# A change to a kernel

A Trainium2 kernel in raw Bass. Each change is traced through the code before it is run; then its result is given, and at the end why.

## The inputs

From the reference program:

~~~python
kernel_name = 'mk_prb_d1_jaxref_r8_3a9162'
~~~

The reference program's inputs, by name, type and shape:

~~~text
L0_attn_x: float32 [8, 512, 128]
L0_attn_norm_w: float32 [128]
L0_attn_in_proj_w: float32 [512, 128]
L0_attn_conv_w: float32 [256, 1, 4]
L0_attn_conv_b: float32 [256]
L0_attn_x_proj_w: float32 [40, 256]
L0_attn_dt_proj_w: float32 [256, 8]
L0_attn_dt_proj_b: float32 [256]
L0_attn_A_log: float32 [256, 16]
L0_attn_D_param: float32 [256]
L0_attn_out_proj_w: float32 [128, 256]
L0_ffn_w_router: float32 [8, 128]
L0_ffn_w_gate: float32 [8, 128, 352]
L0_ffn_w_up: float32 [8, 128, 352]
L0_ffn_w_down: float32 [8, 352, 128]
~~~

## The kernel

This version passes the check below. Parts that the changes do not touch are left out, as marked.

~~~python
import numpy as np
import concourse.bass as bass
from concourse import mybir
from contextlib import ExitStack
FP32 = mybir.dt.float32
FP16 = mybir.dt.float16
# ... lines 7 to 13 stand in the diff
    HW = H + 2
    TT = T // P
    NT = NB * TT
# ... lines 17 to 23 stand in the diff
    FS = F // NF
    FW = F - (NF - 1) * FS
    FN = [FS] * (NF - 1) + [FW]
    NJ = 72
# ... lines 28 to 30 left out
    NW = 4
# ... lines 32 to 34 left out
    RMS_EPS = float(np.finfo(np.float32).eps)
    ST_ROOT, ST_NORM = 6, 13
# ... lines 37 to 40 left out
    with ctx:
        def sb(name, shape, dt=FP32):
            return ctx.enter_context(nc.sbuf_tensor(name, shape, dt))
        def sem(name):
            return ctx.enter_context(nc.semaphore(name))
        id_sb = sb("id_sb", [P, P])
        rank_sb = sb("rank_sb", [P, E])
        nw_sb = sb("nw_sb", [P, 1])
        wk_sb = sb("wk_sb", [P, K, C])
        wz_sb = sb("wz_sb", [P, C])
        cb_sb = sb("cb_sb", [P, NH])
        xp_sb = sb("xp_sb", [P, NH, R + 2 * S])
        dtw_full = sb("dtw_sb", [2 * S + R, C])
        dtw_sb = dtw_full[2 * S:2 * S + R, :]
        dd_sb = sb("dd_sb", [P, NH, P])
        dtb_sb = sb("dtb_sb", [P, NH])
# ... lines 57 to 77 left out
        which = sb("which", [P, NJ])
# ... lines 79 to 106 left out
        u_sb = [sb(f"u_sb{i}", [P, NH, T]) for i in range(3)]
        zs_sb = sb("zs_sb", [P, NH, T])
        delta = [sb(f"delta{i}", [P, NH, T]) for i in range(2)]
        du = [sb(f"du{i}", [P, NH, T]) for i in range(2)]
        bct_full = sb("bct_full", [P, T])
        bct = bct_full[0:2 * S + R, :]
        du_t = sb("du_t", [P, 2, T])
        sign_sb = sb("sign_sb", [P, 3])
        cbh_sb = sb("cbh_sb", [P, NH])
        bc_sb = [sb(f"bc_sb{i}", [P, TT, 2 * S]) for i in range(2)]
        sp_m = sb("sp_m", [P, NH, T])
        sp_y = sb("sp_y", [P, NH, T])
        sp_e = sb("sp_e", [P, NH, T])
        sp_d = sb("sp_d", [P, NH, T])
        dbu = [sb(f"dbu{i}", [P, NH, T]) for i in range(2)]
        dbuT = [v[:, :, :].rearrange("p h t -> p (h t)").rearrange("p (t c) -> p t c", c=C) for v in dbu]
        duT = du_t[:, :, :].rearrange("p h t -> p (h t)").rearrange("p (t c) -> p t c", c=C)
        da = [sb(f"da{i}", [P, NH, T]) for i in range(ND)]
        h_sb = [sb(f"h_sb{i}", [P, NH, T]) for i in range(2)]
        g_sb = sb("g_sb", [P, NH, T])
        by_time = lambda v: v[:, :, :].rearrange("p h t -> p (h t)").rearrange("p (t c) -> p t c", c=C)
        y_sb, y_end = by_time(g_sb), by_time(delta[0])
        b_ring = [xn_all[:, :, :].rearrange("p n h -> p (n h)")[:, i * CH * T:(i + 1) * CH * T].rearrange("p (s t) -> p s t", t=T)
# ... lines 130 to 137 stand in the diff
        count = wgu_sb[2][:, NT * E:NT * E + E]
        tkey = wgu_sb[0][0:1, 0:NJ * E].rearrange("p (j e) -> p j e", e=E)
        red4 = wgu_sb[1][:, 512:512 + NT * 4].rearrange("p (n e) -> p n e", e=4)
        red2 = wgu_sb[1][:, 640:640 + NT * 2].rearrange("p (n e) -> p n e", e=2)
# ... lines 142 to 148 left out
        yg = [pair(xh_flat[:, i * 2 * T:(i + 1) * 2 * T]) for i in range(3)]
# ... lines 150 to 152 left out
        assert NH * C == T and K == TT
        bank = [ctx.enter_context(nc.psum_tensor(f"bank{i}", [P, 512], FP32)) for i in range(8)]
        DBU = bank[0:2]
        XD = bank[5]
        HT = [bank[2 + q][:, :].rearrange("p (a c) -> p a c", a=2) for q in range(2)]
        YB = bank[2:4]
        FB = bank[4:6]
        GB, UB = bank[6], bank[7]
# ... lines 161 to 167 stand in the diff
                   exp_rt x_pad acc_w g_mm u_mm bct_rdy dbu_p row_mm dbu_0 b_st b_in0 b_in1 c_in0 c_in1
                   br_mm dbu_rdy da_rdy h_rdy p_rdy acc_mm y_out dd_rdy xc_mm x_th x_half u_rdy v_mm
                   v_out bc_mm bc_rdy z_mm z_rdy z_one o_ev sp_exp sp_ln sp_rem sp_w sp_sum z_th delta_rdy du_rdy
                   dut_mm dut_rdy yb_mm g_rdy o_mm o_rdy o_out""".split()
# ... lines 172 to 230 left out
        own = [delta[1][:, 0:2, :], du[1][:, 0:2, :], g_sb[:, 0:2, :], u_sb[2][:, 0:2, :]]
        def turned(b):
            return b in (0, NB - 2, NB - 1)
# ... lines 234 to 240 stand in the diff
            for i, (n0, n1) in enumerate(XP):
                if i == 1:
                    sp.wait_ge(s["in_first"], FIRST)
                sp.dma_start(x_sb[:, n0:n1, :], x_v[:, n0:n1, :]).then_inc(s[f"in_x{i}"], 16)
            for dst, src_of in ((dtw_sb, dt_proj), (wr_sb[:, :], w_router), (xp_sb[:, :, :], x_proj),
                                (a_sb[:, :, :], a_log), (rank_sb[:, :], rank8), (before_sb[:, :], before), (tri_sb[:, :, :], tri),
                                (lanes_sb[:, :], lanes), (lanes16_sb[:, :], lanes16), (d_sb[:, :], d_par), (wo_sb[:, :, :], w_out)):
                sp.dma_start(dst, src_of).then_inc(s["in_rest"], 16)
            def rows_kept(i):
                sp.wait_ge(s["xn_w"], (i + 1) * NT // 2)
                sp.wait_ge(s["wt_set"], 2)
                n = NT // 2
                sp.dma_start(xn_rows[bass.ds(i * n * P, n * P), :].rearrange("(n p) h -> p n h", p=P),
                             xn_all[:, i * n:(i + 1) * n, :]).then_inc(s[f"xn_o{i}"], 16)
            def store(j):
                wait(sp, "ys_rdy", j + 1)
                sp.dma_start(y_slots[bass.ds(j * P, P), :], ys[j % 2][:, :]).then_inc(s[f"ys_out{j % 2}"], 16)
            def weights(j):
                wait(sp, "dn_mm", j - NW + 1)
                i = j % NW
                e = sp.value_load(texp[0:1, bass.ds(j, 1)], min_val=0, max_val=E - 1)
                sp.dma_start(wgu_sb[i][:, :], w_gu[bass.ds(e, 1), :, :].rearrange("a p f -> p (a f)")).then_inc(s[f"w_in{i}"], 16)
                sp.dma_start(wd_sb[i][:, :, :].rearrange("p c h -> p (c h)"),
                             w_dn[bass.ds(e, 1), :, :].rearrange("a p f -> p (a f)")).then_inc(s[f"w_in{i}"], 16)
            sp.wait_ge(s["ones"], 1)
            def rows_out(b):
                sp.wait_ge(s["bct_rdy"], b + 1)
                sp.dma_start(b_rows[bass.ds(b * 2 * S, 2 * S), :], bct_full[0:2 * S, :]).then_inc(s["b_st"], 16)
            def rows_in(b, c):
                if c == 0:
                    sp.wait_ge(s["b_st"], 16 * (b + 1))
                m = (b - 1) * (S // CH) + c
                wait(sp, "dbu_p", pooled_before(S + CH * (m - 1)))
                sp.dma_start(b_ring[c % 2], b_rows[bass.ds(b * 2 * S + c * CH, CH), :].rearrange("(a s) t -> a (s t)", a=1).to_broadcast([P, CH * T])).then_inc(s[f"b_in{c % 2}"], 16)
            def spread_rows(dst, row, n):
                src_of = b_rows[bass.ds(row, n), :].rearrange("(a s) t -> a (s t)", a=1).to_broadcast([P, n * T])
                return sp.dma_start(dst, src_of)
            def out_rows_in(b, c):
                wait(sp, "p_rdy", 2 * S * b + 2 * CH * (c - 1) if b else 0)
                spread_rows(c_ring[c % 2], b * 2 * S + S + c * CH, CH).then_inc(s[f"c_in{c % 2}"], 16)
# ... lines 281 to 287 stand in the diff
                    out_rows_in(b, 1 + k // 4)
                if b < NB - 1:
                    if k == 4:
# ... lines 291 to 309 left out
            sp.wait_ge(s["xh_pe"], 4)
            out_rows_in(0, 2)
            rows_out(1)
            sp.wait_ge(s["xh_pe"], NB)
# ... lines 314 to 316 left out
            sp.wait_ge(s["acc_w"], NB)
            sp.wait_ge(s["xn_o0"], 16)
            rows_in(1, 0)
            sp.wait_ge(s["xn_o1"], 16)
            rows_in(1, 1)
            out_rows_in(1, 0)
            sp.wait_ge(s["texp_rdy"], 1)
# ... lines 324 to 328 left out
            for b in (5, 0, 1, 2, 6, 3, 4):
                if b in (5, 6):
                    sp.wait_ge(s["o_rdy"], b + 1)
                elif b in SUMMED:
                    sp.wait_ge(s["comb"], b + 1)
                else:
                    sp.wait_ge(s[f"both{b}"], 16 * TT)
                sp.dma_start(out_v[:, b * TT:(b + 1) * TT, :], acc[:, b * TT:(b + 1) * TT, :]).then_inc(s["o_out"], 16)
            for i in range(2):
                wait(sp, "o_rdy", NB + i)
                n = (NB - 1) * TT + 2 * i
                sp.dma_start(out_v[:, n:n + 2, :], acc[:, n:n + 2, :]).then_inc(s["o_out"], 16)
            sp.wait_ge(s["o_out"], 16 * (NB + 1))
        def raise_sum(eng, ops, b, hf):
            eng.wait_ge(s["sp_exp"], 2 * b + hf + 1)
            ops.tensor_tensor(sp_m[:, hf, :], sp_m[:, hf, :], sp_y[:, hf, :], ALU.add).then_inc(s["sp_sum"], 1)
        def correct(eng, ops, b, hf):
            eng.wait_ge(s["sp_corr"], b)
            eng.wait_ge(s["sp_sum"], 2 * b + hf + 1)
            ops.tensor_tensor(sp_m[:, hf, :], sp_m[:, hf, :], sp_e[:, hf, :], ALU.subtract).then_inc(s["sp_rem"], 1)
        def remainder(eng, ops, b, halves=(0, 1)):
            for hf in halves:
                raise_sum(eng, ops, b, hf)
            for hf in halves:
                correct(eng, ops, b, hf)
        def softplus(eng, ops, b, q, halves=(0, 1)):
            eng.wait_ge(s["sp_ln"], b + 2)
# ... lines 356 to 358 left out
            for hf in halves:
                eng.wait_ge(s["sp_rem"], 2 * b + hf + 1)
                ops.tensor_tensor(delta[q][:, hf, :], sp_d[:, hf, :], sp_m[:, hf, :], ALU.add).then_inc(s["delta_rdy"], 1)
        def input_scale(eng, ops, b, q, halves=(0, 1)):
            if b == 2:
                eng.wait_ge(s["dut_mm"], 2)
            for hf in halves:
                eng.wait_ge(s["delta_rdy"], 2 * b + hf + 1)
# ... lines 367 to 374 stand in the diff
                act.wait_ge(s["st"], n)
                nc.scalar.activation(both[1][:, :, sl], both[0][:, :, sl], ACT.Sqrt).then_inc(s["rms_rt"], 1)
            def xh_out(b):
                act.wait_ge(s["xh_pe"], b + 1)
                nc.scalar.activation(xhT[:, b, K - 1:], XHB[:, :], ACT.Copy).then_inc(s["xhT_c"], 1)
            def totals_out():
                act.wait_ge(s["tot_mm"], 1)
                nc.scalar.activation(totc[:, :], LGB[:, 0:2], ACT.Copy).then_inc(s["tot_out"], 1)
            def ranks_out():
                act.wait_ge(s["rk_mm"], 1)
                nc.scalar.activation(wgu_sb[2][:, 0:NT * E + E], LGB[:, 0:NT * E + E], ACT.Copy).then_inc(s["rk_out"], 1)
# ... lines 386 to 392 stand in the diff
                i = IN_SBUF.index(n)
                for hf in range(NH):
                    if i >= ND:
# ... lines 396 to 398 left out
                    nc.scalar.activation(da_of(n)[:, hf, :], delta[b % 2][:, hf, :], ACT.Exp,
                                         scale=a_sb[:, hf, k:k + 1]).then_inc(s["da_rdy"], 1)
            def decay_bank(n, hf):
# ... lines 402 to 408 left out
                nc.scalar.activation(bank_of(b, m)[:, :], delta[b % 2][:, hf, :], ACT.Exp,
                                     scale=a_sb[:, hf, k:k + 1]).then_inc(s["da_rdy"], 1)
            def scaled(n):
# ... lines 412 to 421 left out
                for t in range(TT):
                    last = nc.scalar.activation(dbuT[k % 2][:, t, :], duT[:, t, :], ACT.Copy,
                                                scale=bc_sb[q][:, t, k:k + 1])
                last.then_inc(s["dbuT_a"], 1)
            def input_turned(i):
                if i == 1:
                    act.wait_ge(s["o_rdy"], 5)
                for c in range(2):
                    act.wait_ge(s["dut_mm"], 2 * i + c + 1)
                    at = bank[2 + c] if i == 0 else FB[1 - c]
                    nc.scalar.activation(duT[:, 2 * c:2 * c + 2, :], at[:, :].rearrange("p (a c) -> p a c", a=2),
                                         ACT.Copy).then_inc(s["dut_rdy"], 1)
# ... lines 434 to 536 left out
            def z_gate(b, k):
# ... lines 538 to 548 left out
                nc.scalar.activation(zs_sb[:, hf, :], z_bank(b)[:, :], ACT.Tanh, scale=0.5).then_inc(s["z_th"], 1)
                if 0 < b < 6:
                    act.wait_ge(s["z_th"], 2 * b + i + 1)
                    nc.scalar.activation(zs_sb[:, hf, :], zs_sb[:, hf, :], ACT.Identity, bias=sign_sb[:, 0:1]).then_inc(s["z_one"], 1)
            def projected(b):
                act.wait_ge(s["o_mm"], b + 1)
                act.wait_ge(s["z_rdy"], 2 * b + 3)
                nc.scalar.activation(du_t[:, 1, :], FB[0][:, :], ACT.Copy).then_inc(s["o_ev"], 1)
            def y_evac(b):
                last = (b + 1) * S if b < NB - 1 else (NB - 1) * S + TURNED + 1
                for i in range(2):
                    wait(act, "acc_mm", 2 * last - 1 + i)
                    at = y_sb if b < NB - 1 else y_end
                    nc.scalar.activation(at[:, 2 * i:2 * i + 2, :], HT[i], ACT.Copy).then_inc(s["y_out"], 1)
            def slots_out(j):
                act.wait_ge(s["xt_mm"], j + 1)
                wait(act, "u_mm", j - 1)
                nc.scalar.activation(xT[j % 2][:, :], XD[:, 0:P], ACT.Copy).then_inc(s["xt_rdy"], 1)
# ... lines 567 to 569 left out
                nc.scalar.activation(wts[:, j:j + 1], at[:, H + 1:H + 2], ACT.Identity, bias=at[:, H:H + 1],
                                     scale=second[:, j:j + 1]).then_inc(s["wt_rdy"], 1)
            def gate_out(j):
                act.wait_ge(s["g_mm"], j + 1)
                wait(act, "ga_rdy", j)
                nc.scalar.activation(th[:, :], GB[0:FW, 0:NF * P], ACT.Tanh, scale=0.5).then_inc(s["th_rdy"], 1)
            def out_out(j):
# ... lines 577 to 579 left out
                nc.scalar.activation(ys[j % 2][:, :], XD[:, P:P + H], ACT.Copy, scale=wts[:, j:j + 1]).then_inc(s["ys_rdy"], 1)
            def silu(c, hf):
                act.wait_ge(s["xc_mm"], 2 * c + hf + 1)
                if hf == 0:
                    act.wait_ge(s["in_late"], 32)
                nc.scalar.activation(u_sb[c % 3][:, hf, :], FB[hf][:, :], ACT.Silu,
                                     bias=cb_sb[:, hf:hf + 1]).then_inc(s["u_rdy"], 1)
            def half_tanh(c, hf):
# ... lines 588 to 592 left out
                nc.scalar.activation(at, FB[0][:, :], ACT.Tanh, scale=0.5,
                                     bias=cbh_sb[:, hf:hf + 1]).then_inc(s["x_th"], 1)
                act.wait_ge(s["x_th"], 2 * (c - 1) + hf + 1)
                nc.scalar.activation(at, at, ACT.Identity, scale=0.5, bias=sign_sb[:, 2:3]).then_inc(s["x_half"], 1)
            def rows(c):
                act.wait_ge(s["br_mm"], c + 1)
                wait(act, "b_st", 16 * c)
                nc.scalar.activation(bct, FB[0][0:2 * S + R, :], ACT.Copy).then_inc(s["bct_rdy"], 1)
            def magnitudes(c, hf):
# ... lines 602 to 604 left out
                at = FB[0 if c else hf]
                if c:
                    nc.scalar.activation(sp_m[:, hf, :], at[:, :], ACT.Relu, bias=dtb_sb[:, hf:hf + 1])
                nc.scalar.activation(sp_y[:, hf, :], at[:, :], ACT.Abs, bias=dtb_sb[:, hf:hf + 1]).then_inc(s["v_out"], 1)
            def vanishing(c, hf):
                act.wait_ge(s["v_out"], 2 * c + hf + 1)
                nc.scalar.activation(sp_y[:, hf, :], sp_y[:, hf, :], ACT.Exp, scale=-1.0).then_inc(s["sp_exp"], 1)
            def rounded(c):
                act.wait_ge(s["sp_exp"], 2 * c + 2)
                nc.scalar.activation(sp_d[:, :, :], sp_y[:, :, :], ACT.Identity, bias=sign_sb[:, 0:1]).then_inc(s["sp_w"], 1)
            def corrected(c):
                act.wait_ge(s["sp_w"], c)
                nc.scalar.activation(sp_e[:, :, :], sp_d[:, :, :], ACT.Identity, bias=sign_sb[:, 1:2]).then_inc(s["sp_corr"], 1)
            def logarithm(c):
                act.wait_ge(s["sp_corr"], c)
                nc.scalar.activation(sp_d[:, :, :], sp_d[:, :, :], ACT.Ln).then_inc(s["sp_ln"], 1)
            def columns(c):
                act.wait_ge(s["bc_mm"], 1 + max(c - 5, 0))
# ... lines 623 to 630 stand in the diff
            act.wait_ge(s["in_rest"], REST)
            nc.scalar.activation(a_sb[:, :, :], a_sb[:, :, :], ACT.Exp).then_inc(s["a_ready"], 1)
            rows(0)
            xh_out(1)
# ... lines 635 to 647 stand in the diff
            half_tanh(1, 0)
            input_turned(0)
            scaled(1)
            decay(1)
            xh_out(3)
            for k in range(S):
                step0(k)
            for b in range(1, NB):
                for k in range(S):
# ... lines 657 to 665 stand in the diff
            for i, v in enumerate((1.0, -1.0, 0.5)):
# ... lines 667 to 685 stand in the diff
            nc.gpsimd.tensor_scalar(wo_sb[:, :, :], wo_sb[:, :, :], 0.5, 1.0, ALU.mult, ALU.mult).then_inc(s["w_scaled"], 1)
            for hf in range(NH):
                nc.gpsimd.tensor_scalar(dd_sb[:, hf, :], id_sb[:, :], d_sb[:, hf:hf + 1], 1.0, ALU.mult, ALU.mult).then_inc(s["dd_rdy"], 1)
            for b in range(NB):
                pool.wait_ge(s["xh_w"], b * TT + TT)
# ... lines 691 to 698 left out
            def tree(dst, v, t4, t2, op):
                rt(nc.gpsimd.tensor_tensor(t4, v[:, :, 0:4], v[:, :, 4:8], op))
                rt(nc.gpsimd.tensor_tensor(t2, t4[:, :, 0:2], t4[:, :, 2:4], op))
                rt(nc.gpsimd.tensor_tensor(dst, t2[:, :, 0], t2[:, :, 1], op))
            pool.wait_ge(s["oh_out"], 1)
            nc.gpsimd.tensor_tensor(sel[:, :, :], oh1, oh2, ALU.add).then_inc(s["sel_rdy"], 1)
            rt(nc.gpsimd.tensor_tensor(kk[:, :], m2[:, :], m1[:, :], ALU.subtract))
            nc.gpsimd.tensor_tensor(kk[:, :], kk[:, :], irms[:, :], ALU.mult).then_inc(s["top_rdy"], 1)
# ... lines 707 to 709 left out
            pool.wait_ge(s["ones"], 6)
            e0, e1 = [v[:, E:] for v in ends]
            rt(nc.gpsimd.tensor_scalar(tiles[:, :], count, 63.5, 1.0 / P, ALU.add, ALU.mult))
# ... lines 713 to 718 left out
            rt(nc.gpsimd.tensor_tensor(base[:, :], e1, tiles[:, :], ALU.subtract))
            rt(nc.gpsimd.tensor_scalar(base[:, :], base[:, :], float(P), 0.0, ALU.mult, ALU.add))
            rt(nc.gpsimd.tensor_tensor(rank, rank, base[:, :].unsqueeze(1).to_broadcast([P, NT, E]), ALU.add))
            for c, oh in enumerate((oh1, oh2)):
                rt(nc.gpsimd.tensor_tensor(key, oh, rank, ALU.mult))
# ... lines 724 to 745 left out
            def scaled(n):
# ... lines 747 to 753 left out
                nc.gpsimd.tensor_tensor(dbu[k % 2][:, :, :], du[b % 2][:, :, :],
                                        b_ring[c % 2][:, k % CH, :].unsqueeze(1).to_broadcast([P, NH, T]),
                                        ALU.mult).then_inc(s["dbu_p"], 1)
# ... lines 757 to 770 left out
            def gate_z(b, i):
                hf = 1 - i
                pool.wait_ge(s["z_one"], 2 * b - 1 + i)
                nc.gpsimd.tensor_tensor(zs_sb[:, hf, :], zs_sb[:, hf, :], du_t[:, hf, :], ALU.mult).then_inc(s["z_rdy"], 1)
# ... lines 775 to 830 left out
        def _(dve):
            cnt = [0]
            def st(ins):
                cnt[0] += 1
                ins.then_inc(s["st"], 1)
                dve.wait_ge(s["st"], cnt[0])
# ... lines 837 to 863 left out
            def rows_normed(n0, n1):
                for n in range(n0, n1):
                    nc.vector.tensor_scalar(xh_all[:, n, :], x_sb[:, n, :], mean[:, n:n + 1], sxh[:, n:n + 1],
                                            ALU.subtract, ALU.mult).then_inc(s["xh_w"], 1)
            def choices():
                bcast = lambda v: v[:, :].unsqueeze(2).to_broadcast([P, NT, E])
                ranks = rank_sb[:, :].unsqueeze(1).to_broadcast([P, NT, E])
                dve.wait_ge(s["in_rest"], REST)
                dve.wait_ge(s["lgmm"], NT)
                st(nc.vector.tensor_copy(lg, LGB[:, 0:NT * E].rearrange("p (n e) -> p n e", e=E)))
                for m, oh in ((m1, oh1), (m2, oh2)):
# ... lines 875 to 878 left out
                    last = nc.vector.tensor_tensor(oh, bcast(kk), ranks, ALU.is_equal)
# ... lines 880 to 882 left out
                last.then_inc(s["oh_out"], 1)
            def weights():
# ... lines 885 to 889 left out
                for i, p in enumerate((p1, p2)):
                    nc.vector.tensor_scalar(xn_all[:, :, H + i], p[:, :], 0.5, None, ALU.mult).then_inc(s["wt_set"], 1)
            def one_hots(g):
# ... lines 893 to 901 left out
                nc.vector.tensor_tensor(hi_val[i][:, :, :], hi_val[i][:, :, :], spread(val[:, v0:v0 + NG8], NJ), ALU.mult).then_inc(s["hi_rdy"], 1)
            def sources():
# ... lines 904 to 907 left out
                nc.vector.scalar_tensor_tensor(src[:, 0:NJ], which[:, :], 2048.0, wts, ALU.add, ALU.subtract).then_inc(s["src_rdy"], 1)
# ... lines 909 to 917 left out
            def scan(b, k, hf):
# ... lines 919 to 934 left out
                nc.vector.tensor_tensor_scan(at, da_of(n)[:, hf, :] if n in IN_SBUF else at, inp, 0.0,
                                             ALU.mult, ALU.add).then_inc(s["h_rdy"], 1)
            def product(b, k, hf):
# ... lines 938 to 949 left out
                nc.vector.tensor_tensor(h_sb[k % 2][:, hf, :], bank_of(b, 2 * k + hf)[:, :], row, ALU.mult).then_inc(s["p_rdy"], 1)
            def gate(b):
# ... lines 952 to 954 left out
                for hf in range(NH):
                    nc.vector.tensor_tensor(g_sb[:, hf, :], zs_sb[:, hf, :], YB[hf][:, :], ALU.mult).then_inc(s["g_rdy"], 1)
            def unit(c, hf):
                dve.wait_ge(s["x_half"], 2 * (c - 1) + hf + 1)
                at = u_sb[c % 3][:, hf, :]
                nc.vector.scalar_tensor_tensor(at, FB[0][:, :], cb_sb[:, hf:hf + 1], at,
                                               ALU.add, ALU.mult).then_inc(s["u_rdy"], 1)
# ... lines 962 to 966 left out
            def first_product(j):
                dve.wait_ge(s["th_rdy"], j + 1)
                wait(dve, "hid_rdy", j)
                nc.vector.scalar_tensor_tensor(ga[:, :], th[:, :], 1.0, GB[0:FW, 0:NF * P], ALU.add, ALU.mult).then_inc(s["ga_rdy"], 1)
            def second_product(j):
# ... lines 972 to 974 left out
                nc.vector.tensor_tensor(hid[j % 2][:, :], ga[:, :], UB[0:FW, 0:NF * P], ALU.mult).then_inc(s["hid_rdy"], 1)
# ... lines 976 to 1031 left out
                    combine(COMBINE_AT[b * S + k])
            def z_gate(b, k):
                i, hf = z_turn(b, k), z_step(b)[k]
                wait(dve, "z_rdy", 2 * b + i)
# ... lines 1036 to 1055 stand in the diff
                nc.vector.tensor_tensor(delta[0][:, hf, :], sp_e[:, hf, :], sp_m[:, hf, :], ALU.add).then_inc(s["delta_rdy"], 1)
# ... lines 1057 to 1069 stand in the diff
            first_step(1)
            input_scale(dve, nc.vector, 0, 0, (1,))
            dve.wait_ge(s["row_mm"], 1)
            first_input(0)
# ... lines 1074 to 1081 left out
            for hf in range(NH):
                wait(dve, "acc_mm", 2 * S * (b + 1) - 1 + hf)
                dve.wait_ge(s["z_rdy"], 2 * b + 2)
                nc.vector.tensor_tensor(g_sb[:, hf, :], zs_sb[:, hf, :], YB[hf][:, :], ALU.mult).then_inc(s["g_rdy"], 1)
# ... lines 1086 to 1091 left out
        def _(pe):
            MM = nc.tensor.matmul
            wk_flat = wk_sb[:, :, :].rearrange("p k c -> p (k c)")
            def keep(at, start=True):
                MM(at, id_sb[:, :], wk_flat[:, 0:at.shape[1]], start=start, stop=True, skip_group_check=True)
            def xh_turn(b):
                if b > 0:
                    pe.wait_ge(s["xhT_c"], b)
                for t in range(TT):
                    pe.wait_ge(s["xh_w"], b * TT + t + 1)
                    last = nc.tensor.transpose(XHB[:, t * P:(t + 1) * P], xh_all[:, b * TT + t, :], id_sb[:, :])
                last.then_inc(s["xh_pe"], 1)
# ... lines 1104 to 1108 left out
            def totals():
                pe.wait_ge(s["sel_rdy"], 1)
                pe.wait_ge(s["ones"], 1)
                for i in range(2):
                    last = MM(LGB[:, i:i + 1], sel_v[:, i * P:(i + 1) * P], one_sb[:, :], start=True, stop=True)
                last.then_inc(s["tot_mm"], 1)
            def ranking():
# ... lines 1116 to 1120 left out
                for i in range(2):
                    last = MM(LGB[:, NT * E:NT * E + E], col(i), tri_sb[:, i, NT * E:], start=(i == 0), stop=(i == 1))
                last.then_inc(s["rk_mm"], 1)
# ... lines 1124 to 1131 left out
            def dbu_turn(b, k, halves=(0, 1)):
                n = b * S + k
                pe.wait_ge(s["dbuT_a"], turned_before(n) + 1)
                for hf in halves:
                    wait(pe, "p_rdy", freed(b, 2 * k + hf))
                    at = bank_of(b, 2 * k + hf)
                    for t in range(TT):
                        last = nc.tensor.transpose(at[:, t * P:(t + 1) * P], dbuT[k % 2][:, t, hf * P:(hf + 1) * P], id_sb[:, :])
                    last.then_inc(s["dbu_rdy"], 1)
            def input_turn(b, q):
# ... lines 1142 to 1150 left out
                for i in range(2):
                    for t in (2 * i, 2 * i + 1):
                        for hf in range(NH):
                            at = FB[1 - i] if b else bank[2 + i]
                            last = nc.tensor.transpose(at[:, (t % 2) * C + hf * P:(t % 2) * C + (hf + 1) * P],
                                                       du[q][:, hf, t * P:(t + 1) * P], id_sb[:, :])
                    last.then_inc(s["dut_mm"], 1)
            def accumulate(n):
                b, k = n // S, n % S
                if b == NB - 1 and k > TURNED:
                    for hf in range(NH):
                        wait(pe, "p_rdy", 2 * n + hf + 1)
                        MM(YB[hf][:, :], id_sb[:, :], h_sb[k % 2][:, hf, :], start=False, stop=(k == S - 1),
# ... lines 1164 to 1168 left out
                for i in range(2):
                    for t in (2 * i, 2 * i + 1):
                        for hf in range(NH):
                            last = MM(HT[i][:, t % 2, hf * P:(hf + 1) * P], h_sb[k % 2][:, hf, t * P:(t + 1) * P], id_sb[:, :],
                                      is_transpose=True, start=(k == 0 and t % 2 == 0 and hf == 0), stop=(k == S - 1),
                                      skip_group_check=True)
                    last.then_inc(s["acc_mm"], 1)
            def skip(b, banks=(0, 1)):
                if b == 0:
                    pe.wait_ge(s["dd_rdy"], NH)
                for i in banks:
                    for t in (2 * i, 2 * i + 1):
                        for hf in range(NH):
                            last = MM(HT[i][:, t % 2, hf * P:(hf + 1) * P], u_sb[b % 3][:, hf, t * P:(t + 1) * P], dd_sb[:, hf, :],
                                      start=False, stop=False, skip_group_check=True)
            def conv(c, hf, taps):
                at = FB[hf if c == 0 else 0]
                if 0 in taps:
# ... lines 1187 to 1193 stand in the diff
                        pe.wait_ge(s["o_ev"], c - 2)
                    elif c > 2:
                        pe.wait_ge(s["z_th"], 2 * c - 2)
                    if c == 0 and hf == 0:
# ... lines 1198 to 1204 stand in the diff
                        last.then_inc(s["xc_mm"], 1)
            def rows(c):
                pe.wait_ge(s["u_rdy"], 2 * c + 2)
                if c == 0:
                    pe.wait_ge(s["in_rest"], REST)
# ... lines 1210 to 1213 left out
                for hf in range(NH):
                    last = MM(FB[0][0:2 * S + R, :], xp_sb[:, hf, :], u_sb[c % 3][:, hf, :], start=(hf == 0), stop=(hf == 1))
                last.then_inc(s["br_mm"], 1)
            def steps_mm(c, hf):
                pe.wait_ge(s["bct_rdy"], c + 1)
                if c and hf:
                    pe.wait_ge(s["v_out"], 2 * c + 1)
                MM(FB[0 if c else hf][:, :], dtw_sb[:, hf * P:(hf + 1) * P], bct_full[2 * S:2 * S + R, :],
                   start=True, stop=True).then_inc(s["v_mm"], 1)
            def columns(c):
# ... lines 1224 to 1230 stand in the diff
                    pe.wait_ge(s["z_rdy"], 2 * c)
                for t in range(TT):
                    last = nc.tensor.transpose(FB[c in (0, 6)][:, t * P:(t + 1) * P], bct_full[:, t * P:(t + 1) * P], id_sb[:, :])
                last.then_inc(s["bc_mm"], 1)
            def z_mm(b, k):
                i, hf = z_turn(b, k + 1), z_step(b)[k + 1]
                if i and 0 < b < 6:
                    pe.wait_ge(s["z_th"], 2 * b + 1)
                elif i:
                    pe.wait_ge(s["z_rdy"], 2 * b + 1)
# ... lines 1241 to 1246 stand in the diff
                        pe.wait_ge(s["dut_rdy"], 6)
                MM(z_bank(b)[:, :], wz_sb[:, hf * P:(hf + 1) * P], xhT[:, b, K - 1:], start=True,
                   stop=True).then_inc(s["z_mm"], 1)
            def y_turn(b):
                pe.wait_ge(s["y_out"], 2 * b + 2)
                at = y_sb if b < NB - 1 else y_end
                for hf in range(NH):
                    for t in range(TT):
                        last = MM(YB[hf][:, t * P:(t + 1) * P], at[:, t, hf * P:(hf + 1) * P], id_sb[:, :], is_transpose=True,
                                  start=(t == 0), stop=(b < NB - 1), skip_group_check=True)
                    last.then_inc(s["yb_mm"], 1)
            def part(b, c):
# ... lines 1259 to 1269 left out
                last = MM((GB, UB)[i % 2][:, :], id_sb[:, :], yg[i % 4][:, c, :], start=(c == 0), stop=(c == 1 and b < 5),
                          skip_group_check=True)
                if c:
                    last.then_inc(s["part_mm"], 1)
            def last_parts(c):
# ... lines 1275 to 1279 left out
                for h in range(2):
                    MM((GB, UB)[h][:, 0:2 * H], id_sb[:, :], yg[i % 4][:, c, 2 * h * H:2 * (h + 1) * H], start=(c == 0), stop=False,
                       skip_group_check=True)
            def project(b, at, half=None):
                pe.wait_ge(s["g_rdy"], 2 * b + 2)
                for t in range(TT) if half is None else (2 * half, 2 * half + 1):
                    for hf in range(NH):
                        last = MM(at[:, t * H:(t + 1) * H], g_sb[:, hf, t * P:(t + 1) * P], wo_sb[:, hf, :],
                                  start=(hf == 0 and half is None), stop=(hf == 1), skip_group_check=True)
                if half != 0:
                    last.then_inc(s["o_mm"], 1)
            def slots_turn(j):
# ... lines 1292 to 1296 left out
                nc.tensor.transpose(XD[:, 0:P], xs[j % NXS][:, 0:H], id_sb[:, :]).then_inc(s["xt_mm"], 1)
            def down(j):
# ... lines 1299 to 1301 left out
                for c in range(NF):
                    last = MM(XD[:, P:P + H], hid[j % 2][0:FN[c], c * P:(c + 1) * P], wd_sb[j % NW][0:FN[c], c, :], start=(c == 0), stop=(c == NF - 1))
                last.then_inc(s["dn_mm"], 1)
            def gate(j):
                pe.wait_ge(s["xt_rdy"], j + 1)
                pe.wait_ge(s[f"w_in{j % NW}"], 32 * (j // NW + 1))
                wait(pe, "ga_rdy", j)
                for c in range(NF):
                    last = MM(GB[0:FW, c * P:(c + 1) * P], wgu_sb[j % NW][:, c * FS:c * FS + FW], xT[j % 2][:, :], start=True, stop=True)
                last.then_inc(s["g_mm"], 1)
            def up(j):
                wait(pe, "hid_rdy", j)
                for c in range(NF):
                    last = MM(UB[0:FW, c * P:(c + 1) * P], wgu_sb[j % NW][:, F + c * FS:F + c * FS + FW], xT[j % 2][:, :], start=True, stop=True)
                last.then_inc(s["u_mm"], 1)
# ... lines 1317 to 1352 left out
            def step(b, k):
# ... lines 1354 to 1401 left out
                    keep(GB[:, 0:256 if g + 1 in BY_PE else 512])
                elif b == 7 and k in (1, 3, 5, 12):
                    pe.wait_ge(s["hid_rdy"], NJ)
# ... lines 1405 to 1414 stand in the diff
                    part(b0, c)
                if b == NB - 1 and k in (13, 14):
# ... lines 1417 to 1425 stand in the diff
                conv(0, hf, range(K - 1, -1, -1))
            rows(0)
            xh_turn(1)
# ... lines 1429 to 1431 left out
            MM(bank[0][:, :], id_sb[0:2 * S, 0:1].to_broadcast([2 * S, P]), bct_full[0:2 * S, :],
# ... lines 1433 to 1441 left out
            keep(LGB[:, 2 * C - 2 * H + 2 * E:])
# ... lines 1443 to 1448 left out
            for hf in range(NH):
                pe.wait_ge(s["g_rdy"], 2 * (NB - 1) + hf + 1)
                for i in range(2):
                    for t in (2 * i, 2 * i + 1):
                        last = MM((GB, UB)[i][:, (t % 2) * H:(t % 2 + 1) * H], g_sb[:, hf, t * P:(t + 1) * P], wo_sb[:, hf, :],
# ... lines 1454 to 1460 stand in the diff
           L0_ffn_w_router, L0_ffn_w_gate, L0_ffn_w_up, L0_ffn_w_down):
    import concourse.bacc as bacc
    from concourse.bass_utils import run_bass_kernel_spmd
    def halves(a):
        a = np.asarray(a)
        return a.reshape(2, 128, -1).transpose(1, 0, 2)
    def thirds(a):
        a = np.asarray(a)
        out = np.zeros((8, 128, 3, 128), a.dtype)
        for c in range(3):
            n = 117 + (c == 2)
            out[:, 0:n, c] = a[:, 117 * c:117 * c + n]
        return out.reshape(8, 128, 384)
    token = np.arange(128)[:, None] + 128 * np.arange(32)[None, :]
# ... lines 1475 to 1482 stand in the diff
        "dt_b": halves(L0_attn_dt_proj_b)[:, :, 0],
        "a_log": halves(L0_attn_A_log),
        "d_par": halves(L0_attn_D_param)[:, :, 0],
        "w_out": halves(np.asarray(L0_attn_out_proj_w).T),
        "w_router": np.asarray(L0_ffn_w_router).T,
        "w_gu": np.concatenate([np.asarray(L0_ffn_w_gate), np.asarray(L0_ffn_w_up)], axis=2),
        "w_dn": thirds(L0_ffn_w_down),
        "ident": np.eye(128, dtype=np.float32),
        "rank8": np.tile(8.0 - np.arange(8, dtype=np.float32), (128, 1)),
        "before": np.triu(np.ones((128, 128), np.float32), 1),
        "tri": np.concatenate([np.kron(np.triu(np.ones((32, 32)), 1), np.eye(8)), np.tile(np.eye(8), (32, 1))],
                              axis=1).astype(np.float32).reshape(2, 128, 264).transpose(1, 0, 2),
        "lanes": np.arange(72, dtype=np.float32).reshape(1, 72),
        "lanes16": np.concatenate([np.tile(np.repeat(np.arange(128), 8), (128, 1)), np.tile(np.repeat(np.arange(72), 8), (128, 1)),
                                   token - 2048 + (token >= 2048)], axis=1).astype(np.float16),
# ... lines 1498 to 1500 left out
    for name in _IN:
        a = np.ascontiguousarray(arrays[name])
        sent[f"in_{name}"] = a
        args.append(nc.dram_tensor(f"in_{name}", a.shape, mybir.dt.from_np(a.dtype), kind="ExternalInput").ap())
# ... lines 1505 to 1507 left out
    b_rows = nc.dram_tensor("b_rows", (8 * 32, 512), FP32, kind="Internal").ap()
    build(nc, *args, xn_rows, y_slots, b_rows, out)
    r = run_bass_kernel_spmd(nc, [sent], core_ids=[0])
    return r.results[0]["out"].reshape(8, 512, 128)
~~~

## The check

Each version is built for the chip and then run in the instruction-level simulator with its race detector on. The run must end, and the outputs must be finite and agree with the reference within bounds. A version can fail by a data race, a semaphore race, a deadlock, NaN or inf, wrong values, a read of memory that it has not written, or a refusal by the build. The simulator fills memory that was never written with NaN and refuses most reads of bytes that still belong to an earlier tile. The race detector takes semaphore waits and drains, with what follows from them, as order. Queue order serves between TensorE's matmuls and transposes, except in the row-tile case below; on another engine it does not order a compute instruction's write after an earlier compute instruction's read, whatever the distance. It also counts as data races, when nothing orders them, two engines on one PSUM bank and 32-partition quadrant, reads included; two matmuls from different row tiles of one tiling mode into one bank and quadrant; and two Pool instructions in which different Q7 cores both read or both write the same 16 partitions, the cores being counted from each operand's start partition. A wait on an engine's compute instruction covers its earlier compute instructions. Most reads of SBUF or PSUM bytes last written under another tensor's name are refused, padding included.

## Change 1, to the kernel above

~~~diff
--- before.py
+++ after.py
@@ -7,7 +7,7 @@
 ALU = mybir.AluOpType
 ACT = mybir.ActivationFunctionType
 AX = mybir.AxisListType
-def build(nc, x, norm_w, w_in, conv_w, conv_b, x_proj, dt_proj, dt_b, a_log, d_par, w_out,
+def build(nc, x, norm_w, w_x, w_z, conv_w, conv_b, x_proj, dt_proj, dt_b, a_log, d_par, w_out,
           w_router, w_gu, w_dn, ident, rank8, before, tri, lanes, lanes16, xn_rows, y_slots, b_rows, out):
     P = 128
     NB, T, H = 8, 512, 128
@@ -17,7 +17,7 @@
     NH = 2
     C = NH * P
     S = 16
-    K = conv_w.shape[0]
+    K = conv_w.shape[2]
     R = dt_proj.shape[0]
     E, F = w_gu.shape[0], w_gu.shape[2] // 2
     NF = 3
@@ -130,8 +130,9 @@
                   for i in range(2)]
         c_ring = [xh_all[:, :, :].rearrange("p n h -> p (n h)")[:, i * CH * T:(i + 1) * CH * T].rearrange("p (s t) -> p s t", t=T)
                   for i in range(2)]
-        win_sb = sp_e[:, 0, :]
-        cw_sb = y_sb[:, :, :]
+        wx_sb = sp_e[:, 0, 0:C].rearrange("p (g h) -> p g h", g=NH)
+        cw_sb = sp_e[:, 1, 0:NH * K].rearrange("p (g k) -> p g k", g=NH)
+        tap_sb = sp_y[:, :, :].rearrange("p g t -> p (g t)").rearrange("p (k c) -> p k c", c=C)
         part_of = lambda i: wgu_sb[i // 2][:, (i % 2) * NT * E:(i % 2 + 1) * NT * E].rearrange("p (n e) -> p n e", e=E)
         lg, key, oh1, oh2 = [part_of(i) for i in range(4)]
         rank = wgu_sb[2][:, 0:NT * E].rearrange("p (n e) -> p n e", e=E)
@@ -161,7 +162,7 @@
         DAB2, DAB3 = (bank[0], bank[1]), (bank[0], bank[1], bank[5])
         XHB, LGB, MAP = bank[6], bank[7], bank[6]
         z_bank = lambda b: FB[0] if b else UB
-        names = """in_taps in_first in_late in_rest sp_relu sp_one c_own0 c_own1 c_own2 c_own3 in_x0 in_x1 in_x2 in_x3 w_in0 w_in1 w_in2 w_in3 w_scaled ones rk_mm xs_in0 xs_in1
+        names = """in_wx in_z taps_rdy taps_mm wk_rdy in_first in_late in_rest sp_relu0 sp_relu1 sp_one c_own0 c_own1 c_own2 c_own3 in_x0 in_x1 in_x2 in_x3 w_in0 w_in1 w_in2 w_in3 w_scaled ones rk_mm xs_in0 xs_in1
                    xs_in2 xs_in3 xs_in4 wt_set which_rdy wt_rdy xn_o0 xn_o1 xt_mm xt_rdy th_rdy ga_rdy hid_rdy dn_mm ys_rdy ys_out0 ys_out1 first0
                    first1 first2 first3 first4 first5 first6 first7 both0 both1 both2 both3 both4 both5 both6 both7 part_mm comb dbuT_a sp_corr a_ready stats_bn st rms_rt xn_w xh_w
                    xh_pe xhT_c lgmm oh_out rt top_rdy sel_rdy tot_mm tot_out rk_out slot_rdy texp_rdy lohi_rdy lo_rdy hi_set hi_rdy map_mm src_rdy
@@ -234,7 +235,7 @@
         block = ctx.enter_context(nc.Block())
         x_v = x.rearrange("(n p) h -> p n h", p=P)
         out_v = out.rearrange("(n p) h -> p n h", p=P)
-        FIRST, REST = 16 * 3, 16 * 11
+        FIRST, REST = 16 * 2, 16 * 11
         XP = ((0, 4), (4, 12), (12, 22), (22, 32))
         @block.sync
         def _(sp):
@@ -281,7 +282,6 @@
             def own_rows(i):
                 if i == 0:
                     sp.wait_ge(s["b_st"], 16)
-                    sp.wait_ge(s["w_scaled"], 5)
                 spread_rows(own[i].rearrange("p s t -> p (s t)"), S + 2 * i, 2).then_inc(s[f"c_own{i}"], 16)
             def step(b, k):
                 if k in (1, 4, 8):
@@ -367,8 +367,11 @@
                 ops.tensor_tensor(du[q][:, hf, :], delta[q][:, hf, :], u_sb[b % 3][:, hf, :], ALU.mult).then_inc(s["du_rdy"], 1)
         @block.scalar
         def _(act):
-            for dst, src_of in ((win_sb[:, :], w_in), (nw_sb[:, :], norm_w), (id_sb[:, :], ident)):
+            for dst, src_of in ((wx_sb, w_x), (cw_sb, conv_w)):
+                act.dma_start(dst, src_of).then_inc(s["in_wx"], 16)
+            for dst, src_of in ((id_sb[:, :], ident), (nw_sb[:, :], norm_w)):
                 act.dma_start(dst, src_of).then_inc(s["in_first"], 16)
+            act.dma_start(wz_sb[:, :], w_z).then_inc(s["in_z"], 16)
             for dst, src_of in ((cb_sb[:, :], conv_b), (dtb_sb[:, :], dt_b)):
                 act.dma_start(dst, src_of).then_inc(s["in_late"], 16)
             def root(n, sl):
@@ -386,7 +389,23 @@
             def spread_choices():
                 act.wait_ge(s["top_rdy"], 1)
                 nc.scalar.activation(p2[:, :], kk[:, :], ACT.Exp).then_inc(s["exp_rt"], 1)
+            def tap(k):
+                for hf in range(NH):
+                    nc.scalar.activation(tap_sb[:, k, hf * P:(hf + 1) * P], wx_sb[:, hf, :], ACT.Copy,
+                                         scale=cw_sb[:, hf, k:k + 1]).then_inc(s["taps_rdy"], 1)
+            def taps_out(i):
+                act.wait_ge(s["in_first"], FIRST)
+                act.wait_ge(s["taps_mm"], 2 - i)
+                nc.scalar.activation(wk_sb[:, 2 * i:2 * i + 2, :], bank[2 + i][:, :].rearrange("p (a c) -> p a c", a=2),
+                                     ACT.Copy, scale=nw_sb[:, 0:1]).then_inc(s["wk_rdy"], 1)
+            nc.scalar.preload_act_table_set("sqrt_and_others")
+            act.wait_ge(s["in_wx"], 32)
+            act.wait_ge(s["ones"], 6)
+            for k in range(K - 1, -1, -1):
+                tap(k)
             root(ST_ROOT, slice(0, TT))
+            taps_out(1)
+            taps_out(0)
             xh_out(0)
             def decay(n):
                 b, k = n // S, n % S
@@ -623,8 +642,8 @@
                 nc.scalar.activation(bc_sb[c % 2][:, :, :], FB[c in (0, 6)][:, :].rearrange("p (t c) -> p t c", t=TT)[:, :, 0:2 * S],
                                      ACT.Copy).then_inc(s["bc_rdy"], 1)
             def first_logarithm(hf):
-                act.wait_ge(s["sp_one"], hf + 1)
-                nc.scalar.activation(sp_e[:, hf, :], sp_d[:, hf, :], ACT.Ln).then_inc(s["sp_ln"], 1)
+                act.wait_ge(s["sp_exp"], hf + 1)
+                nc.scalar.activation(sp_e[:, hf, :], sp_y[:, hf, :], ACT.Ln, bias=1.0).then_inc(s["sp_ln"], 1)
             root(ST_NORM + ST_ROOT, slice(TT, NT))
             silu(0, 0)
             silu(0, 1)
@@ -635,13 +654,13 @@
             for hf in range(NH):
                 magnitudes(0, hf)
                 vanishing(0, hf)
+            nc.scalar.activation(sp_m[:, 0, :], FB[0][:, :], ACT.Relu, bias=dtb_sb[:, 0:1]).then_inc(s["sp_relu0"], 1)
+            first_logarithm(0)
+            first_logarithm(1)
             xh_out(2)
             nc.scalar.activation(cbh_sb[:, :], cb_sb[:, :], ACT.Copy, scale=0.5)
             act.wait_ge(s["a_ready"], 1)
             nc.scalar.activation(a_sb[:, :, :], a_sb[:, :, :], ACT.Copy, scale=-1.0).then_inc(s["a_ready"], 1)
-            act.wait_ge(s["w_scaled"], 6)
-            first_logarithm(0)
-            first_logarithm(1)
             columns(0)
             act.wait_ge(s["a_ready"], 2)
             decay(0)
@@ -657,9 +676,6 @@
                     step(b, k)
         @block.gpsimd
         def _(pool):
-            with nc.allow_non_contiguous_dma(reason="taps over all partitions"):
-                pool.dma_start(cw_sb[:, :, :].rearrange("p k c -> p (k c)"),
-                               conv_w.rearrange("(a k) c -> a (k c)", a=1).to_broadcast([P, K * C])).then_inc(s["in_taps"], 16)
             nc.gpsimd.memset(xhT[:, :, 0:K - 1], 0.0).then_inc(s["x_pad"], 1)
             nc.gpsimd.memset(bct_full[:, :], 0.0).then_inc(s["x_pad"], 1)
             nc.gpsimd.memset(one_sb[:, :], 1.0).then_inc(s["ones"], 1)
@@ -667,19 +683,15 @@
                 nc.gpsimd.memset(sign_sb[:, i:i + 1], v).then_inc(s["ones"], 1)
             for i in range(2):
                 nc.gpsimd.memset(ends[i][:, 0:E], 0.0).then_inc(s["ones"], 1)
-            pool.wait_ge(s["in_first"], FIRST)
-            pool.wait_ge(s["in_taps"], 16)
-            nc.gpsimd.tensor_scalar(wk_sb[:, 0, :], win_sb[:, 0:C], nw_sb[:, 0:1], 1.0, ALU.mult, ALU.mult).then_inc(s["w_scaled"], 1)
-            pool.wait_ge(s["w_scaled"], 1)
-            for k in range(K - 1, -1, -1):
-                nc.gpsimd.tensor_tensor(wk_sb[:, k, :], wk_sb[:, 0, :], cw_sb[:, k, :], ALU.mult).then_inc(s["w_scaled"], 1)
-            nc.gpsimd.tensor_scalar(wz_sb[:, :], win_sb[:, C:2 * C], nw_sb[:, 0:1], 1.0, ALU.mult, ALU.mult).then_inc(s["w_scaled"], 1)
             def normal(n0, n1):
                 for n in range(n0, n1):
                     nc.gpsimd.tensor_scalar(xn_all[:, n, 0:H], x_sb[:, n, :], mean[:, n:n + 1], rstd[:, n:n + 1],
                                             ALU.subtract, ALU.mult).then_inc(s["xn_w"], 1)
-            pool.wait_ge(s["st"], ST_NORM)
+            pool.wait_ge(s["xh_w"], TT)
             normal(0, TT)
+            pool.wait_ge(s["in_first"], FIRST)
+            pool.wait_ge(s["in_z"], 16)
+            nc.gpsimd.tensor_scalar(wz_sb[:, :], wz_sb[:, :], nw_sb[:, 0:1], 1.0, ALU.mult, ALU.mult).then_inc(s["w_scaled"], 1)
             pool.wait_ge(s["st"], 2 * ST_NORM)
             normal(TT, NT)
             pool.wait_ge(s["in_rest"], REST)
@@ -1036,20 +1048,20 @@
                 dve.wait_ge(s["z_th"], 2 * b + i + 1)
                 nc.vector.scalar_tensor_tensor(zs_sb[:, hf, :], zs_sb[:, hf, :], 1.0, z_bank(b)[:, :], ALU.add,
                                                ALU.mult).then_inc(s["z_rdy"], 1)
-            def relu(hf):
-                dve.wait_ge(s["v_out"], hf + 1)
-                nc.vector.tensor_scalar(sp_m[:, hf, :], FB[hf][:, :], dtb_sb[:, hf:hf + 1], 0.0, ALU.add, ALU.max).then_inc(s["sp_relu"], 1)
+            def second_relu():
+                dve.wait_ge(s["v_out"], 2)
+                nc.vector.tensor_scalar(sp_m[:, 1, :], FB[1][:, :], dtb_sb[:, 1:2], 0.0, ALU.add, ALU.max).then_inc(s["sp_relu1"], 1)
             def one_more(hf):
                 dve.wait_ge(s["sp_exp"], hf + 1)
                 nc.vector.tensor_scalar(sp_d[:, hf, :], sp_y[:, hf, :], 1.0, None, ALU.add).then_inc(s["sp_one"], 1)
             def lost(hf):
                 dve.wait_ge(s["sp_one"], hf + 1)
-                nc.vector.scalar_tensor_tensor(sp_y[:, hf, :], sp_d[:, hf, :], -1.0, sp_y[:, hf, :],
+                nc.vector.scalar_tensor_tensor(sp_d[:, hf, :], sp_d[:, hf, :], -1.0, sp_y[:, hf, :],
                                                ALU.add, ALU.subtract).then_inc(s["sp_sum"], 1)
             def regained(hf):
                 dve.wait_ge(s["sp_sum"], hf + 1)
-                dve.wait_ge(s["sp_relu"], hf + 1)
-                nc.vector.tensor_tensor(sp_m[:, hf, :], sp_m[:, hf, :], sp_y[:, hf, :], ALU.subtract).then_inc(s["sp_rem"], 1)
+                dve.wait_ge(s[f"sp_relu{hf}"], 1)
+                nc.vector.tensor_tensor(sp_m[:, hf, :], sp_m[:, hf, :], sp_d[:, hf, :], ALU.subtract).then_inc(s["sp_rem"], 1)
             def first_step(hf):
                 dve.wait_ge(s["sp_ln"], hf + 1)
                 dve.wait_ge(s["sp_rem"], hf + 1)
@@ -1057,13 +1069,12 @@
             def first_input(hf):
                 dve.wait_ge(s["du_rdy"], hf + 1)
                 nc.vector.tensor_tensor(dbu[0][:, hf, :], du[0][:, hf, :], bank[0][:, :], ALU.mult).then_inc(s["dbu_0"], 1)
-            relu(0)
             one_more(0)
             lost(0)
-            relu(1)
             one_more(1)
+            lost(1)
             regained(0)
-            lost(1)
+            second_relu()
             first_step(0)
             input_scale(dve, nc.vector, 0, 0, (0,))
             regained(1)
@@ -1187,7 +1198,7 @@
                     if c in (1, 2) and hf:
                         pe.wait_ge(s["u_rdy"], 2 * c + 1)
                     elif c == 1:
-                        pe.wait_ge(s["sp_relu"], 1)
+                        pe.wait_ge(s["sp_relu0"], 1)
                     elif c == 2:
                         pe.wait_ge(s["v_out"], 2 * c)
                     elif c > 2 and hf:
@@ -1198,7 +1209,7 @@
                         pe.wait_ge(s["x_pad"], 2)
                 for tap in taps:
                     if c == 0 and hf == 0:
-                        pe.wait_ge(s["w_scaled"], 1 + K - tap)
+                        pe.wait_ge(s["wk_rdy"], 2 - tap // 2)
                     last = MM(at[:, :], wk_sb[:, tap, hf * P:(hf + 1) * P], xhT[:, c, tap:tap + T],
                               start=(tap == taps[0] if c == 0 else tap == 0), stop=(tap == taps[-1] if c == 0 else tap == K - 1))
                     if tap == (0 if c == 0 else K - 1):
@@ -1224,7 +1235,7 @@
                 pe.wait_ge(s["bct_rdy"], c + 1)
                 pe.wait_ge(s["v_out"], 2 * c + 2)
                 if c == 0:
-                    pe.wait_ge(s["sp_relu"], 2)
+                    pe.wait_ge(s["sp_relu1"], 1)
                 elif c == 6:
                     pe.wait_ge(s["ys_rdy"], NJ)
                 elif c:
@@ -1241,6 +1252,7 @@
                 else:
                     if b == 0:
                         pe.wait_ge(s["rk_out"], 1)
+                        pe.wait_ge(s["w_scaled"], 1)
                     elif b < NB - 1:
                         pe.wait_ge(s["v_out"], 2 * b + 4)
                     else:
@@ -1405,10 +1417,10 @@
                     pe.wait_ge(s["comb"], 3 if k > 8 else 1)
                     keep(UB[:, 0:256])
                 if b > 5 and k in (PROJECT_AT[b] - 1, PROJECT_AT[b]):
-                    pe.wait_ge(s["w_scaled"], 7)
+                    pe.wait_ge(s["w_scaled"], 2)
                     project(b - 1, GB, k - PROJECT_AT[b] + 1)
                 elif k == PROJECT_AT[b]:
-                    pe.wait_ge(s["w_scaled"], 7)
+                    pe.wait_ge(s["w_scaled"], 2)
                     pe.wait_ge(s["u_rdy"], 2 * (b + 2) + 1)
                     project(b - 1, FB[0])
                 for b0, c in SUM_AT.get(g, ()):
@@ -1417,9 +1429,18 @@
                     last_parts(k - 13)
                 if k + 1 in z_step(b):
                     z_mm(b, k)
+            def taps_turn(k):
+                for hf in range(NH):
+                    pe.wait_ge(s["taps_rdy"], 2 * (K - 1 - k) + hf + 1)
+                    last = nc.tensor.transpose(bank[2 + k // 2][:, (k % 2) * C + hf * P:(k % 2) * C + (hf + 1) * P],
+                                               tap_sb[:, k, hf * P:(hf + 1) * P], id_sb[:, :])
+                if k % 2 == 0:
+                    last.then_inc(s["taps_mm"], 1)
             pe.wait_ge(s["in_first"], FIRST)
+            for k in range(K - 1, -1, -1):
+                taps_turn(k)
             for i in range(3):
-                MM(LGB[:, :], id_sb[:, :], win_sb[:, :], start=True, stop=True)
+                MM(LGB[:, :], id_sb[:, :], tap_sb[:, 0:2, :], start=True, stop=True)
             xh_turn(0)
             pe.wait_ge(s["xhT_c"], 1)
             for hf in range(NH):
@@ -1454,7 +1475,7 @@
                                   start=False, stop=(hf == NH - 1), skip_group_check=True)
                     if hf == NH - 1:
                         last.then_inc(s["o_mm"], 1)
-_IN = ["x", "norm_w", "w_in", "conv_w", "conv_b", "x_proj", "dt_proj", "dt_b", "a_log", "d_par", "w_out",
+_IN = ["x", "norm_w", "w_x", "w_z", "conv_w", "conv_b", "x_proj", "dt_proj", "dt_b", "a_log", "d_par", "w_out",
        "w_router", "w_gu", "w_dn", "ident", "rank8", "before", "tri", "lanes", "lanes16"]
 def kernel(L0_attn_x, L0_attn_norm_w, L0_attn_in_proj_w, L0_attn_conv_w, L0_attn_conv_b, L0_attn_x_proj_w,
            L0_attn_dt_proj_w, L0_attn_dt_proj_b, L0_attn_A_log, L0_attn_D_param, L0_attn_out_proj_w,
@@ -1475,8 +1496,9 @@
     arrays = {
         "x": np.asarray(L0_attn_x).reshape(4096, 128),
         "norm_w": np.asarray(L0_attn_norm_w).reshape(128, 1),
-        "w_in": np.asarray(L0_attn_in_proj_w).T,
-        "conv_w": np.asarray(L0_attn_conv_w)[:, 0, :].T,
+        "w_x": halves(np.asarray(L0_attn_in_proj_w)[:256]),
+        "w_z": np.asarray(L0_attn_in_proj_w)[256:].T,
+        "conv_w": halves(np.asarray(L0_attn_conv_w)[:, 0, :]),
         "conv_b": halves(L0_attn_conv_b)[:, :, 0],
         "x_proj": halves(np.roll(np.asarray(L0_attn_x_proj_w), -8, axis=0).T),
         "dt_proj": np.asarray(L0_attn_dt_proj_w).T,
~~~

### Trace

1. Diff in order.
   - `build` takes `w_x`, `w_z` in place of `w_in`; `K = conv_w.shape[2]`.
   - `wx_sb` and `cw_sb` become views of `sp_e`; `tap_sb` is a view of all of `sp_y`.
   - Names: adds `in_wx in_z taps_rdy taps_mm wk_rdy sp_relu0 sp_relu1`, drops `in_taps sp_relu`.
   - `FIRST` becomes 32; `own_rows` loses its `w_scaled` wait.
   - ACT: new DMAs, `tap`, `taps_out`, a table preload, a Relu of half 0, and an earlier `first_logarithm` reading `sp_y` with `bias=1.0`.
   - Pool: tap DMA and products removed; `wz_sb` scaled in place; `normal(0, TT)` waits on `xh_w`.
   - DVE: `second_relu`; `lost` writes `sp_d`; `regained` reads it.
   - PE: `taps_turn` into banks 2 and 3, warm-up operand `tap_sb`, changed waits in `conv`, `columns`, `z_mm` and the projections.
   - Host arrays follow.

2. Shapes. `halves(in_proj[:256])` gives [128, 2, 128], matching `wx_sb`, which is 256 elements split 2 by 128. `halves(conv_w[:, 0, :])` gives [128, 2, 4], so K is 4 and `cw_sb` is [P, 2, 4]. `tap_sb` needs 4*256 = 1024 elements, exactly 2*512 in `sp_y`. `w_z` is [128, 256], as `wz_sb`. `_IN` has the order of `build`'s arguments.

3. Values of the taps. `tap(k)` writes channel p of half hf, over h, as in_proj times conv weight. The transpose puts h on partitions and c at `(k % 2) * C + hf * P`; `taps_out` then scales row h by `nw_sb`. So `wk_sb[h, k, c]` is norm*in_proj*conv, the old product in another association.

4. Do the tap counts line up? ACT runs k = 3, 2, 1, 0, with `taps_rdy` 1 to 8. PE for k=3 waits 1 and 2, for k=2 waits 3 and 4, for k=0 waits 7 and 8. `taps_mm` rises after k=2 (bank 3 full) and k=0 (bank 2 full). `taps_out(1)` waits 1 and reads bank 3; `taps_out(0)` waits 2 and reads bank 2. `conv` waits `2 - tap // 2`: 1 for taps 3 and 2, 2 for taps 1 and 0. While ACT reads bank 3, PE writes bank 2, then bank 7 in the warm-up and bank 6 in `xh_turn`. No bank meets another engine. The next writer of banks 2 and 3 is on PE after `wk_rdy` reached 2.

5. Is there a cycle at the start? ACT issues its DMAs first, then needs `in_wx` 32 (two DMAs, full total) and `ones` 6, which is 1+3+2 Pool memsets preceded by no wait. PE needs `in_first` 32, two ACT DMAs. `root` needs DVE statistics. PE turns the taps before `xh_turn(0)`, so `taps_out` can finish. No cycle.

6. Reuse of `sp_e` on ACT: the taps read `wx_sb` and `cw_sb`, and `first_logarithm` later writes `sp_e`. Queue order would not order this write after the read. `taps_out(0)` waits `taps_mm` 2, which PE raises after waiting `taps_rdy` 8, so the reads are complete. This also replaces the removed `w_scaled` 6 wait.

7. Reuse of `sp_y`: PE reads `tap_sb` in transposes and in three warm-up matmuls. `magnitudes(0, hf)` reads a `steps_mm` result; its own wait lines are left out, but that result can only follow `bct_rdy`, for which ACT's `rows(0)` waited `br_mm` 1, a later PE instruction than all those reads. Closed.

8. Softplus, batch 0. ACT raises `v_out` 1, `sp_exp` 1, `v_out` 2, `sp_exp` 2, then `sp_relu0`, then `sp_ln` 1 and 2. DVE: `one_more(0)` gives `sp_one` 1; `lost(0)` forms (w-1)-y in `sp_d`, `sp_sum` 1; the second half gives 2 and 2; `regained(0)` waits `sp_sum` 1 and `sp_relu0` 1; `second_relu` then precedes `regained(1)`, which needs `sp_relu1`. Ln of y+1 uses one rounding, per the Trainium skill on the affine, so it equals Ln of the old rounded `sp_d`. ACT no longer reads `sp_d`, so overwriting it is free of ACT.

9. Bank order there: conv 1 overwrites FB[0] after `sp_relu0`, a later ACT instruction than the Abs. `columns(0)` overwrites FB[1] after `v_out` 2 and `sp_relu1` 1. DVE reads FB[1] only after `v_out` 2, so the ACT read is over. Could PE need `sp_relu0` before `steps_mm(0, 1)`? The calling lines are left out; the printed lines give `steps_mm` only `bct_rdy` for c=0, so nothing shown makes a cycle.

10. Batch 1 rewrites `sp_y`, `sp_m`, `sp_d`, `sp_e`. Are batch 0's readers finished? `rows(1)` on PE waits `u_rdy` 4, made by DVE's `unit(1, 1)` after the whole DVE prologue of `lost` and `regained`; ACT waits the resulting `br_mm`. ACT's own Ln reads precede `half_tanh`, whose `act.wait_ge(s["x_th"], ...)` covers earlier ACT work. Closed by these chains. Later counts of `sp_sum`, `sp_rem`, `sp_ln` remain 2 after batch 0.

11. `wz_sb`: the ACT DMA completes into `in_z` 16, Pool scales in place, `w_scaled` 1; `z_mm` at b=0, i=0 waits it, and later PE uses follow. `wo_sb` is the second increment, and both projections wait 2. `own_rows` loses a wait that guarded `cw_sb` in `g_sb`; no tap bytes live there now.

12. `normal(0, TT)` waits `xh_w` 4 rather than `st` 13. Those four DVE rows need `mean` and `sxh`; where `rstd` is formed is left out. A wait on an engine's compute instruction covers its earlier compute instructions, so a scale formed before the rows is covered.

13. New operands. Pointer scales on ACT are legal per the Trainium skill, and Relu and Copy are filler in every set. The float `bias=1.0` and the table preload depend on the builder and show no conflict. The warm-up `rhs` is [P, 2, 256], contiguous 512 elements for a 512-column bank. Net five more semaphores.

14. Nothing printed yields a fault. The riskiest access is the Abs into `sp_y` over `tap_sb`, closed by `br_mm` ahead of `bct_rdy`. The residual doubt is in builder calls and the left-out `rstd` order. Forecast: a pass.

Verdict before the run: it passes the check (chance of passing: 79 in 100).

### Result

The version passed the check. It also gave the right result on a Trainium2 chip.

## Why change 1 passed

A near version failed with a data race:

~~~text
RaceCondition: Single-core race (core 0)
READ(sign_sb) without proper synchronization with prior op WRITE(sign_sb) which is Pool instruction #10, but this READ is only synchronized with Pool instructions through #6.
Prior Instruction I-3772 :  PL Memset out=[dt.float32@sign_sb_set+2:[[3, 128], [1, 1]]] mode=Const constant=1056964608  update:S[ones]++1
Current Instruction I-1884 : ACT Activation wait:S[x_th]>=1 out=[dt.float32@u_sb1_set:[[1024, 128], [1, 512]]] in=[dt.float32@u_sb1_set:[[1024, 128], [1, 512]], dt.float32@sign_sb_set+2:[[3, 128], [1, 1]], 0.5, 0] func=ActivationFunctionType.Identity  update:S[x_half]++1
~~~

From that version to this one:

~~~diff
--- before.py
+++ after.py
@@ -401,4 +401,5 @@
             nc.scalar.preload_act_table_set("sqrt_and_others")
             act.wait_ge(s["in_wx"], 32)
+            act.wait_ge(s["ones"], 6)
             for k in range(K - 1, -1, -1):
                 tap(k)
~~~

The riskiest place is the Pool-written constant `sign_sb[:, 2:3]`, which ACT's `half_tanh` reads as a bias. Before the change, ACT executed `act.wait_ge(s["w_scaled"], 6)` ahead of `half_tanh(1, 0)`. The sixth `w_scaled` came from Pool's `wz_sb` scaling, issued after the memsets, and by the check's rule a wait on an engine's compute instruction covers its earlier compute instructions. The change removes that wait and moves the tap products to ACT and PE, so convolution now waits on `wk_rdy`, an ACT increment.

What closes the gap is `act.wait_ge(s["ones"], 6)`. Its count is 1 for `one_sb`, 3 for `sign_sb` and 2 for `ends`, so all three constants are written before any tap.

The near version differs by that line alone. Its message names the pair: Pool instruction #10, the memset of `sign_sb+2` to 1056964608 (the bits of 0.5), against ACT's Identity after `x_th>=1`, ordered only through Pool #6. Likely #6 is the second `x_pad` memset, reached through PE's `x_pad` wait. The deciding rule, that the detector takes waits as order, comes from the check and the message. The passing version also gave the right result on a chip; the near one on a chip was not run.

The trace in hindsight. The forecast was right, but the trace did not see what the deciding line is for. Step 5 counted `ones` 6 correctly as "1+3+2 Pool memsets" and used it only to rule out a cycle. Step 6 said the `taps_mm` chain "also replaces the removed `w_scaled` 6 wait"; that holds for `sp_e` alone, because the removed wait also ordered `sign_sb`, which `ones` 6 now does.

Steps 7, 9, 10 and 12 rested partly on left-out lines: the waits in `magnitudes`, the calls of `steps_mm` and `unit`, and where `rstd` is formed. The pass settles these for the check, together with step 13's doubts about `bias=1.0` and the table preload.

To carry over. When a change removes an engine's wait on another engine, list every buffer that wait ordered, small memset constants included, and find for each the new wait that covers its write before the first read.
